# A change to a kernel

A Trainium2 kernel in raw Bass for eight cores. Each change is traced through the code before it is run; then its result is given, and at the end why.

## The inputs

From the reference program:

~~~python
kernel_name = 'mk_adj_resnorm_d2_adj_r2_c2de1d'
~~~

The reference program's inputs, by name, type and shape, before any split over the cores:

~~~text
x: float32 [128, 64, 512]
adj: float32 [64, 64]
L0_gnn_W_lang: float32 [512, 512]
L0_gnn_W_grav: float32 [512, 512]
L0_gnn_W_V: float32 [512, 512]
L0_gnn_W_O: float32 [512, 512]
L0_gnn_gate_logit: float32 []
L0_gnn_log_sigma: float32 []
L1_gnn_bias: float32 [512]
~~~

## The kernel

This version passes the check below. Parts that the changes do not touch are left out, as marked.

~~~python
from contextlib import ExitStack
import concourse.bass as bass
from concourse import mybir
CORES = 8
GRAPHS, NODES, DIM = 128, 64, 512
PART = 128
TOKENS = GRAPHS * NODES // CORES
BLOCK = 512
NB = TOKENS // BLOCK
TPB = BLOCK // PART
TILES = TOKENS // PART
DC = DIM // PART
SQUARE = 32
QUADRANTS = PART // SQUARE
WARM_UP = 8
SMALL_COLS = 2 * NODES + 2
EPS = 1e-8
LN_EPS = 1e-5
LANG, GRAV = 0, 1
Z_FILLS = 2 * DC
M_FILL = NB * Z_FILLS
Y_FILL = M_FILL + DC
OUT_ON_DVE = (7,)
OUT_ON_ACT = tuple(t for t in range(TILES) if t not in OUT_ON_DVE)
STORED_BY_ACT = (6,)
WHOLE_TILES = (6, 7)
LANG_STEPS = ("TURN_A TURN_B SUM_1 SUM_2 SUM_3 SUM_4 SUM_5 SUM_6 SUM_7 SUM WHOLE_A WHOLE DIAG SQ SQ_MAX POSITIVE TURNED "
              "ROWS COLS DEG DEG_MAX DEG_INV FACTOR SCALED").split()
GRAV_STEPS = ("TURN_A TURN_B SUM_1 SUM_2 SUM_3 SUM_4 SUM_5 SUM_6 SUM_7 SUM WHOLE_A WHOLE DIAG SQ TURNED ROWS DIST MASKED "
              "DEG DEG_MAX DEG_INV FACTOR SCALED").split()
K_STEPS = "K_SUM K_TURNED".split()
def build(nc, x, xT, w_langT, w_gravT, w_v, w_oT, small, bias, out):
    fp32, fp32r = mybir.dt.float32, mybir.dt.float32r
    ALU, ACT, AX = mybir.AluOpType, mybir.ActivationFunctionType, mybir.AxisListType
    x_blk = x.rearrange("(s t p) d -> s p t d", t=TPB, p=PART)
    out_tile = out.rearrange("(t p) d -> t p d", p=PART)
    with ExitStack() as ctx:
        def sb(name, shape, dt=fp32):
            return ctx.enter_context(nc.sbuf_tensor(name, shape, dt))
        def sem(name):
            return ctx.enter_context(nc.semaphore(name))
        stage = [sb(f"stage{n}", [PART, DC, DIM]) for n in range(4)]
        lang_raw, hT_raw0, grav_raw, hT_raw1 = stage
        v_raw, o_raw = lang_raw, hT_raw0
        x_in = [grav_raw, hT_raw1]
        o_blk = [v_raw, o_raw]
        def split_pair(name):
            return sb(f"{name}_hi", [PART, DC, DIM], fp32r), sb(f"{name}_lo", [PART, DC, DIM], fp32r)
        lang_hi, lang_lo = split_pair("lang")
        grav_hi, grav_lo = split_pair("grav")
        v_hi, v_lo = split_pair("v")
        o_hi, o_lo = split_pair("o")
        hT_split = [split_pair(f"hT{b}") for b in range(NB)]
        hT_hi, hT_lo = [p[0] for p in hT_split], [p[1] for p in hT_split]
        M_hi, M_lo = lang_hi, lang_lo
        zT = sb("zT", [PART, DC, 2, 2, BLOCK], fp32r)
# ... lines 57 to 63 left out
        S = [sb(f"S{w}", [PART, TPB, NODES]) for w in range(2)]
        D = [sb(f"D{w}", [PART, TPB, NODES]) for w in range(2)]
        scale_turned = [sb(f"scale_turned{w}", [PART, TPB, SQUARE]) for w in range(2)]
        scale_cols = [sb(f"scale_cols{w}", [PART, TPB, NODES]) for w in range(2)]
        K = sb("K", [PART, TPB, NODES])
        K_turned = sb("K_turned", [PART, TPB, NODES])
        KT = sb("KT", [PART, TPB, PART])
# ... lines 71 to 95 left out
        ring = [ctx.enter_context(nc.psum_tensor(f"ring{b}", [PART, BLOCK], fp32)) for b in range(4)]
        gram = [ctx.enter_context(nc.psum_tensor(f"gram{w}", [PART, TPB, 2, PART], fp32)) for w in range(2)]
# ... lines 98 to 107 left out
        def bank_before(n):
            earlier = [m for m in range(n) if m not in (DC, DC + 1) and m % 4 == n % 4]
            return earlier[-1]
        lang_loaded = [sem(f"lang_loaded{c}") for c in range(DC)]
        hT0_loaded = [sem(f"hT0_loaded{c}") for c in range(DC)]
        grav_loaded = [sem(f"grav_loaded{c}") for c in range(DC)]
        hT1_loaded = [sem(f"hT1_loaded{c}") for c in range(DC)]
# ... lines 115 to 131 left out
        lang_step = sem("lang_step")
        grav_step = sem("grav_step")
        k_step = sem("k_step")
# ... lines 135 to 147 left out
        negated = [sem(f"negated{n}") for n in range(2)]
# ... lines 149 to 155 left out
        shifted = sem("shifted")
# ... lines 157 to 159 left out
        HI_HT0, HI_GRAV, HI_HT1 = DC, 2 * DC, 3 * DC
        NEG_C_DONE, SCALARS_DONE = 2, 4
        POOL_CONSTANTS, MASK_DONE, W1_DONE = 3, 6, 8
        def z_number(b, w, j):
            return b * Z_FILLS + w * DC + j
        def gram_number(b, w):
            return 2 * b + w
        def lang_at(b, name):
            return len(LANG_STEPS) * b + LANG_STEPS.index(name) + 1
        def grav_at(b, name):
            return len(GRAV_STEPS) * b + GRAV_STEPS.index(name) + 1
        def k_at(b, name):
            return len(K_STEPS) * b + K_STEPS.index(name) + 1
        def low_square(q, m):
            dst = KT[q * SQUARE:(q + 1) * SQUARE, :, m * SQUARE:(m + 1) * SQUARE]
            src = K_turned[m * SQUARE:(m + 1) * SQUARE, :, q % 2 * SQUARE:(q % 2 + 1) * SQUARE]
            return dst, src
        def scale_square(w, q, m):
            dst = scale_cols[w][q * SQUARE:(q + 1) * SQUARE, :, m % 2 * SQUARE:(m % 2 + 1) * SQUARE]
            return dst, scale_turned[w][m * SQUARE:(m + 1) * SQUARE, :, :]
        block = ctx.enter_context(nc.Block())
        @block.sync
        def _(sp):
# ... lines 183 to 186 left out
            for c in range(DC):
                sp.dma_start(grav_raw[:, c, :], w_gravT[c * PART:(c + 1) * PART, :]).then_inc(grav_loaded[c], 16)
            sp.dma_start(small_in[:, :], small).then_inc(small_loaded, 16)
            for c in range(DC):
                sp.dma_start(hT_raw1[:, c, :], xT[1, c]).then_inc(hT1_loaded[c], 16)
            sp.wait_ge(split_lo, LANG_HT0)
            for c in range(DC):
# ... lines 194 to 200 left out
            for t in range(TILES):
                if t in STORED_BY_ACT:
                    continue
                if t in OUT_ON_DVE:
                    sp.wait_ge(out_ready_dve, OUT_ON_DVE.index(t) + 1)
                else:
                    sp.wait_ge(out_ready, OUT_ON_ACT.index(t) + 1)
                sp.dma_start(out_tile[t], o[t]).then_inc(out_stored, 16)
            sp.wait_ge(out_stored, 16 * TILES)
        @block.tensor
        def _(pe):
# ... lines 212 to 247 left out
            def m_fill(i):
# ... lines 249 to 253 left out
                three_pass(fill_bank(n), [(v_hi[:, k, sl], v_lo[:, k, sl], o_hi[:, k, :], o_lo[:, k, :])
                                          for k in range(DC)], filled)
            def y_fill(t):
                n = Y_FILL + t
                if t >= 2:
                    pe.wait_ge(taken_lo, n - 1)
                b, sl = t // TPB, slice(t % TPB * PART, (t % TPB + 1) * PART)
                for c in range(DC):
                    if t == 0:
                        pe.wait_ge(taken_lo, M_FILL + max(c + 1, 2))
                    pe.matmul(fill_bank(n), hT_hi[b][:, c, sl], M_hi[:, c, :], start=c == 0, stop=False)
                    pe.matmul(fill_bank(n), hT_hi[b][:, c, sl], M_lo[:, c, :], start=False, stop=False)
                    last = pe.matmul(fill_bank(n), hT_lo[b][:, c, sl], M_hi[:, c, :], start=False, stop=c == DC - 1)
                last.then_inc(filled, 1)
            def attend(t):
                b, c, dst = t // TPB, t % TPB, attend_bank[t % 2]
                pe.wait_ge(x_seeded, t + 1)
                if t in WHOLE_TILES:
                    pe.wait_ge(kt_diag, QUADRANTS * (b + 1))
                    pe.wait_ge(kt_off, QUADRANTS * (b + 1))
                    pe.wait_ge(taken_hi, Y_FILL + t + 1)
                    pe.matmul(dst, KT[:, c, :], o[t], start=False, stop=True, skip_group_check=True)\
                        .then_inc(attend_filled, 1)
                    return
                pe.wait_ge(kt_lo_ready, b + 1)
                pe.wait_ge(taken_lo, Y_FILL + t + 1)
                pe.matmul(dst, KT_hi[b][:, c, :], y_hi[t], start=False, stop=False, skip_group_check=True)
                pe.matmul(dst, KT_hi[b][:, c, :], y_lo[t], start=False, stop=False, skip_group_check=True)
                pe.matmul(dst, KT_lo[b][:, c, :], y_hi[t], start=False, stop=True, skip_group_check=True)\
                    .then_inc(attend_filled, 1)
            def mix(t):
                dst = mix_bank[t]
                pe.wait_ge(bias_seeded, t + 1)
                if t in WHOLE_TILES:
                    pe.wait_ge(w1_hi_ready, t + 1)
                    pe.wait_ge(h1_hi_ready, t + 1)
                    pe.matmul(dst, W1_whole[:, WHOLE_TILES.index(t), :], o[t], start=False, stop=True,
                              skip_group_check=True).then_inc(mix_filled, 1)
                    return
                pe.wait_ge(w1_lo_ready, t + 1)
                pe.wait_ge(h1_lo_ready, t + 1)
                pe.matmul(dst, W1_hi[:, t, :], h1_hi[t], start=False, stop=False, skip_group_check=True)
                pe.matmul(dst, W1_lo[:, t, :], h1_hi[t], start=False, stop=False, skip_group_check=True)
                pe.matmul(dst, W1_hi[:, t, :], h1_lo[t], start=False, stop=True, skip_group_check=True)\
                    .then_inc(mix_filled, 1)
            def first_z():
                for k in range(DC):
# ... lines 301 to 306 left out
                    for j in range(DC):
                        sl = slice(j * PART, (j + 1) * PART)
                        pe.matmul(fill_bank(j), lang_hi[:, k, sl], hT_lo[0][:, k, :], start=False, stop=False)
                        last = pe.matmul(fill_bank(j), lang_lo[:, k, sl], hT_hi[0][:, k, :], start=False, stop=k == DC - 1)
                        if k == DC - 1:
                            last.then_inc(filled, 1)
# ... lines 313 to 334 left out
            m_fill(2)
            m_fill(3)
            y_fill(0)
            y_fill(1)
            attend(0)
            y_fill(2)
            attend(1)
            y_fill(3)
            attend(2)
            mix(0)
            y_fill(4)
            attend(3)
            mix(1)
            y_fill(5)
            attend(4)
            mix(2)
            y_fill(6)
            attend(5)
            mix(3)
            y_fill(7)
            attend(6)
            mix(4)
            attend(7)
            mix(5)
            mix(6)
            mix(7)
        @block.scalar
        def _(act):
            def split(raw, hi, c, loaded):
                act.wait_ge(loaded, 16)
                act.activation(hi[:, c, :], raw[:, c, :], ACT.Copy).then_inc(split_hi, 1)
            def take(n, dst):
                act.wait_ge(filled, n + 1)
                act.activation(dst, fill_bank(n), ACT.Copy).then_inc(taken_hi, 1)
            def take_z(b, w, j):
                if b > 0 and j == 0:
                    act.wait_ge(gram_filled, gram_number(b - 1, w) + 1)
                take(z_number(b, w, j), zT[:, j, w, 0, :])
            def take_m(i):
                take(M_FILL + i, M_hi[:, i, :])
            def take_y(t):
                if t == 0:
                    act.wait_ge(gram_filled, 2 * NB)
                take(Y_FILL + t, o[t] if t in WHOLE_TILES else y_hi[t])
            def scale_squares(b, w):
                if w == LANG:
                    act.wait_ge(lang_step, lang_at(b, "TURNED"))
                else:
                    act.wait_ge(grav_step, grav_at(b, "TURNED"))
                for q in range(QUADRANTS):
                    dst, src = scale_square(w, q, q)
                    act.activation(dst, src, ACT.Copy).then_inc(scale_own[w], 1)
            def exponentials(b):
                if b == 0:
                    act.wait_ge(dve_setup, NEG_C_DONE)
                act.wait_ge(grav_step, grav_at(b, "DIST"))
                act.activation(S[GRAV][:, :, :], S[GRAV][:, :, :], ACT.Exp, scale=neg_c[:, 0:1]).then_inc(exp_ready, 1)
            def kt_squares(b):
                if b > 0:
                    act.wait_ge(kt_lo_ready, b)
                act.wait_ge(k_step, k_at(b, "K_TURNED"))
                for q in range(QUADRANTS):
                    dst, src = low_square(q, q)
                    act.activation(dst, src, ACT.Copy).then_inc(kt_diag, 1)
            def kt_high(b):
                act.wait_ge(kt_diag, QUADRANTS * (b + 1))
                act.wait_ge(kt_off, QUADRANTS * (b + 1))
                act.activation(KT_hi[b][:, :, :], KT[:, :, :], ACT.Copy).then_inc(kt_hi_ready, 1)
            def seed_x(t):
                if t % TPB == 0:
                    act.wait_ge(x_loaded[t // TPB], 16)
                if t < 2:
                    act.wait_ge(taken_lo, M_FILL + DC - 2 + t + 1)
                else:
                    act.wait_ge(h1_lo_ready, t - 1)
                act.activation(attend_bank[t % 2], x_tile[t], ACT.Copy).then_inc(x_seeded, 1)
            def seed_bias(t):
                if t == 0:
                    act.wait_ge(bias_loaded, 16)
                    act.wait_ge(lang_step, lang_at(1, "WHOLE"))
                elif t == 2:
                    act.wait_ge(grav_step, grav_at(1, "WHOLE"))
                elif t in (4, 5) and t + 2 not in WHOLE_TILES:
                    act.wait_ge(taken_lo, Y_FILL + t + 3)
                elif t in (4, 5):
                    act.wait_ge(taken_hi, Y_FILL + t + 3)
                elif t >= 6:
                    act.wait_ge(out_ready, OUT_ON_ACT.index(t - 6) + 1)
                act.activation(mix_bank[t], bias_b[:, :], ACT.Copy).then_inc(bias_seeded, 1)
            def h1_high(t):
                dst = o[t] if t in WHOLE_TILES else h1_hi[t]
                act.wait_ge(negated[0], t + 1)
                act.activation(dst, attend_bank[t % 2], ACT.Identity, bias=neg_m[0][:, t:t + 1])\
                    .then_inc(h1_hi_ready, 1)
            def w1_high(t):
                if t == 0:
                    act.wait_ge(pool_setup, W1_DONE)
                dst = W1_whole[:, WHOLE_TILES.index(t), :] if t in WHOLE_TILES else W1_hi[:, t, :]
                act.wait_ge(ln_step[0], t + 1)
                act.activation(dst, W1[:, :], ACT.Copy, scale=rstd[0][:, t:t + 1]).then_inc(w1_hi_ready, 1)
            def out_tile_norm(t):
                act.wait_ge(shifted, t + 1)
                act.activation(o[t], mix_bank[t], ACT.Identity, bias=shift[:, t:t + 1],
                               scale=rstd[1][:, t:t + 1]).then_inc(out_ready, 1)
            def store_tile(t):
                act.wait_ge(out_ready, OUT_ON_ACT.index(t) + 1)
                act.dma_start(out_tile[t], o[t]).then_inc(out_stored, 16)
            def gate_exponentials():
                act.wait_ge(small_loaded, 16)
                act.activation(wtmp[:, 0:1], gate_in, ACT.Exp, scale=-1.0).then_inc(exps_ready, 1)
                act.activation(wtmp[:, 1:2], sigma_in, ACT.Exp, scale=-2.0).then_inc(exps_ready, 1)
            split(hT_raw0, hT_hi[0], 0, hT0_loaded[0])
            split(hT_raw0, hT_hi[0], 1, hT0_loaded[1])
            split(hT_raw0, hT_hi[0], 2, hT0_loaded[2])
            split(hT_raw0, hT_hi[0], 3, hT0_loaded[3])
            split(grav_raw, grav_hi, 0, grav_loaded[0])
            split(grav_raw, grav_hi, 1, grav_loaded[1])
            split(grav_raw, grav_hi, 2, grav_loaded[2])
            gate_exponentials()
            split(grav_raw, grav_hi, 3, grav_loaded[3])
            split(hT_raw1, hT_hi[1], 0, hT1_loaded[0])
            split(hT_raw1, hT_hi[1], 1, hT1_loaded[1])
            take_z(0, LANG, 0)
            take_z(0, LANG, 1)
            take_z(0, LANG, 2)
            take_z(0, LANG, 3)
            split(hT_raw1, hT_hi[1], 2, hT1_loaded[2])
            split(hT_raw1, hT_hi[1], 3, hT1_loaded[3])
            take_z(0, GRAV, 0)
            split(v_raw, v_hi, 0, v_loaded[0])
            split(o_raw, o_hi, 0, o_loaded[0])
            split(v_raw, v_hi, 1, v_loaded[1])
            take_z(0, GRAV, 1)
            split(o_raw, o_hi, 1, o_loaded[1])
            split(v_raw, v_hi, 2, v_loaded[2])
            split(o_raw, o_hi, 2, o_loaded[2])
            split(v_raw, v_hi, 3, v_loaded[3])
            split(o_raw, o_hi, 3, o_loaded[3])
            take_z(0, GRAV, 2)
            take_z(0, GRAV, 3)
            take_z(1, LANG, 0)
            scale_squares(0, LANG)
            take_z(1, LANG, 1)
            take_z(1, LANG, 2)
            scale_squares(0, GRAV)
            take_z(1, LANG, 3)
            exponentials(0)
            take_z(1, GRAV, 0)
            kt_squares(0)
            take_z(1, GRAV, 1)
            kt_high(0)
            take_z(1, GRAV, 2)
            take_z(1, GRAV, 3)
            seed_bias(0)
            seed_bias(1)
            take_m(0)
            scale_squares(1, LANG)
            take_m(1)
            take_m(2)
            seed_bias(2)
            seed_bias(3)
            seed_x(0)
            take_m(3)
            scale_squares(1, GRAV)
            seed_x(1)
            exponentials(1)
            take_y(0)
            take_y(1)
            h1_high(0)
            w1_high(0)
            take_y(2)
            seed_x(2)
            kt_squares(1)
            h1_high(1)
            take_y(3)
            w1_high(1)
            seed_x(3)
            kt_high(1)
            h1_high(2)
            w1_high(2)
            take_y(4)
            seed_x(4)
            h1_high(3)
            w1_high(3)
            take_y(5)
            seed_x(5)
            h1_high(4)
            w1_high(4)
            out_tile_norm(0)
            take_y(6)
            seed_x(6)
            seed_bias(4)
            out_tile_norm(1)
            h1_high(5)
            w1_high(5)
            seed_x(7)
            take_y(7)
            seed_bias(5)
            seed_bias(6)
            h1_high(6)
            w1_high(6)
            seed_bias(7)
            h1_high(7)
            w1_high(7)
            out_tile_norm(2)
            out_tile_norm(3)
            out_tile_norm(4)
            out_tile_norm(5)
            out_tile_norm(6)
            store_tile(6)
        @block.vector
        def _(dve):
            def lang_high(c):
                dve.wait_ge(lang_loaded[c], 16)
                dve.tensor_copy(lang_hi[:, c, :], lang_raw[:, c, :]).then_inc(lang_hi_ready, 1)
# ... lines 550 to 553 left out
            def split(raw, hi, lo, c, n):
                dve.wait_ge(split_hi, n)
                dve.tensor_tensor(lo[:, c, :], raw[:, c, :], hi[:, c, :].bitcast(fp32), ALU.subtract)\
                    .then_inc(split_lo, 1)
            def take(n, hi, lo):
                dve.wait_ge(taken_hi, n + 1)
                dve.tensor_tensor(lo, fill_bank(n), hi.bitcast(fp32), ALU.subtract).then_inc(taken_lo, 1)
            def take_z(b, w, j):
                take(z_number(b, w, j), zT[:, j, w, 0, :], zT[:, j, w, 1, :])
            def take_m(i):
                take(M_FILL + i, M_hi[:, i, :], M_lo[:, i, :])
            def take_y(t):
                take(Y_FILL + t, y_hi[t], y_lo[t])
            def gate_and_width():
                dve.wait_ge(exps_ready, 2)
                dve.tensor_scalar(wtmp[:, 2:3], wtmp[:, 0:1], 1.0, None, ALU.add).then_inc(dve_setup, 1)
                dve.tensor_scalar(neg_c[:, :], wtmp[:, 1:2], -0.5, None, ALU.mult).then_inc(dve_setup, 1)
                dve.wait_ge(dve_setup, 1)
                dve.reciprocal(gain[:, 0:1], wtmp[:, 2:3]).then_inc(dve_setup, 1)
                dve.wait_ge(dve_setup, 3)
                dve.tensor_scalar(gain[:, 1:2], gain[:, 0:1], -1.0, 1.0, ALU.mult, ALU.add).then_inc(dve_setup, 1)
            eye_b = eye.unsqueeze(1).to_broadcast([PART, TPB, NODES])
            mask_t = mask[:, :].unsqueeze(1).to_broadcast([PART, TPB, NODES])
            def over_cols(v):
                return v[:, :].unsqueeze(2).to_broadcast([PART, TPB, NODES])
            step = [lang_step, grav_step]
            at = [lang_at, grav_at]
            def turn_gram(b, w):
                dve.wait_ge(gram_filled, gram_number(b, w) + 1)
                for g in range(2):
                    rows = slice(g * NODES, (g + 1) * NODES)
                    dve.transpose(turned[w][rows, :, :], gram[w][rows, :, 1, rows]).then_inc(step[w], 1)
            def sum_gram(b, w):
                dve.wait_ge(step[w], at[w](b, "TURN_B"))
                for q in range(QUADRANTS):
                    g, rows = q // 2, slice(q * SQUARE, (q + 1) * SQUARE)
                    for c in range(2):
                        mirror = slice((2 * g + c) * SQUARE, (2 * g + c + 1) * SQUARE)
                        cols, turned_cols = slice(c * SQUARE, (c + 1) * SQUARE), slice(
                            q % 2 * SQUARE, (q % 2 + 1) * SQUARE)
                        dve.tensor_tensor(S[w][rows, :, cols], gram[w][rows, :, 0, mirror],
                                          turned[w][mirror, :, turned_cols], ALU.add).then_inc(step[w], 1)
            def whole_gram(b, w):
                dve.wait_ge(step[w], at[w](b, "SUM"))
                for g in range(2):
                    rows = slice(g * NODES, (g + 1) * NODES)
                    dve.tensor_tensor(S[w][rows, :, :], gram[w][rows, :, 1, rows], S[w][rows, :, :], ALU.add)\
                        .then_inc(step[w], 1)
            def diagonal(b, w):
                if b == 0:
                    dve.wait_ge(small_loaded, 16)
                dve.wait_ge(step[w], at[w](b, "WHOLE"))
                dve.tensor_tensor(D[w][:, :, :], S[w][:, :, :], eye_b, ALU.mult).then_inc(step[w], 1)
            def squares(b, w):
                dve.wait_ge(step[w], at[w](b, "DIAG"))
                dve.reduce_sum(scale[w][:, :], D[w][:, :, :], AX.X).then_inc(step[w], 1)
            def turn_scale(b, w):
                dve.transpose(scale_turned[w][:, :, :], scale[w][:, :].unsqueeze(2).to_broadcast([PART, TPB, SQUARE]))\
                    .then_inc(step[w], 1)
            def column_factors(b, w):
                dve.wait_ge(step[w], at[w](b, "TURNED"))
                for q in range(QUADRANTS):
                    dst, src = scale_square(w, q, q ^ 1)
                    dve.tensor_copy(dst, src).then_inc(scale_off[w], 1)
            def columns_ready(b, w):
                dve.wait_ge(scale_off[w], QUADRANTS * (b + 1))
                dve.wait_ge(scale_own[w], QUADRANTS * (b + 1))
            def lang_squares_max(b):
                dve.wait_ge(lang_step, lang_at(b, "SQ"))
                dve.tensor_scalar(sq_max[:, :], scale[LANG][:, :], EPS * EPS, None, ALU.max).then_inc(lang_step, 1)
            def lang_positive(b):
                if b == 0:
                    dve.wait_ge(pool_setup, MASK_DONE)
                dve.wait_ge(lang_step, lang_at(b, "DIAG"))
                dve.scalar_tensor_tensor(S[LANG][:, :, :], S[LANG][:, :, :], 0.0, mask_t, ALU.max, ALU.mult)\
                    .then_inc(lang_step, 1)
            def lang_turn_norms(b):
                dve.wait_ge(rnorm_ready, b + 1)
                turn_scale(b, LANG)
            def lang_rows(b):
                dve.wait_ge(lang_step, lang_at(b, "POSITIVE"))
                dve.tensor_tensor(S[LANG][:, :, :], S[LANG][:, :, :], over_cols(scale[LANG]), ALU.mult)\
                    .then_inc(lang_step, 1)
            def lang_cols(b):
                columns_ready(b, LANG)
                dve.wait_ge(lang_step, lang_at(b, "ROWS"))
                dve.tensor_tensor(S[LANG][:, :, :], S[LANG][:, :, :], scale_cols[LANG][:, :, :], ALU.mult)\
                    .then_inc(lang_step, 1)
            def grav_turn_squares(b):
                dve.wait_ge(grav_step, grav_at(b, "SQ"))
                turn_scale(b, GRAV)
            def grav_rows(b):
                dve.scalar_tensor_tensor(S[GRAV][:, :, :], S[GRAV][:, :, :], -2.0, over_cols(scale[GRAV]),
                                         ALU.mult, ALU.add).then_inc(grav_step, 1)
            def grav_distance(b):
                columns_ready(b, GRAV)
                dve.wait_ge(grav_step, grav_at(b, "ROWS"))
                dve.tensor_tensor(S[GRAV][:, :, :], scale_cols[GRAV][:, :, :], S[GRAV][:, :, :], ALU.add)\
                    .then_inc(grav_step, 1)
            def grav_masked(b):
                dve.wait_ge(exp_ready, b + 1)
                dve.scalar_tensor_tensor(S[GRAV][:, :, :], S[GRAV][:, :, :], 1.0, mask_t, ALU.min, ALU.mult)\
                    .then_inc(grav_step, 1)
            def degrees(b, w):
                dve.wait_ge(step[w], at[w](b, ("COLS", "MASKED")[w]))
                dve.reduce_sum(deg[w][:, :], S[w][:, :, :], AX.X).then_inc(step[w], 1)
            def degrees_max(b, w):
                dve.wait_ge(step[w], at[w](b, "DEG"))
                dve.tensor_scalar(deg[w][:, :], deg[w][:, :], EPS, None, ALU.max).then_inc(step[w], 1)
            def degrees_inverse(b, w):
                dve.wait_ge(step[w], at[w](b, "DEG_MAX"))
                dve.reciprocal(deg[w][:, :], deg[w][:, :]).then_inc(step[w], 1)
            def row_factors(b, w):
                if b == 0:
                    dve.wait_ge(dve_setup, SCALARS_DONE)
                dve.wait_ge(step[w], at[w](b, "DEG_INV"))
                dve.tensor_scalar(deg[w][:, :], deg[w][:, :], gain[:, w:w + 1], None, ALU.mult).then_inc(step[w], 1)
            def scale_kernel(b, w):
                dve.wait_ge(step[w], at[w](b, "FACTOR"))
                dve.tensor_tensor(S[w][:, :, :], S[w][:, :, :], over_cols(deg[w]), ALU.mult).then_inc(step[w], 1)
            def sum_kernels(b):
                dve.wait_ge(lang_step, lang_at(b, "SCALED"))
                dve.wait_ge(grav_step, grav_at(b, "SCALED"))
                dve.tensor_tensor(K[:, :, :], S[LANG][:, :, :], S[GRAV][:, :, :], ALU.add).then_inc(k_step, 1)
            def turn_weights(b):
                dve.wait_ge(k_step, k_at(b, "K_SUM"))
                if b > 0:
                    dve.wait_ge(kt_diag, QUADRANTS * b)
                dve.transpose(K_turned[:, :, :], K[:, :, :]).then_inc(k_step, 1)
            def kt_squares(b):
                if b > 0:
                    dve.wait_ge(kt_hi_ready, b)
                dve.wait_ge(k_step, k_at(b, "K_TURNED"))
                for q in range(QUADRANTS):
                    dst, src = low_square(q, q ^ 1)
                    dve.tensor_copy(dst, src).then_inc(kt_off, 1)
            def kt_low(b):
                dve.wait_ge(kt_hi_ready, b + 1)
                dve.tensor_tensor(KT_lo[b][:, :, :], KT[:, :, :], KT_hi[b][:, :, :].bitcast(fp32), ALU.subtract)\
                    .then_inc(kt_lo_ready, 1)
            def residual_sums(t):
                dve.wait_ge(attend_filled, t + 1)
                dve.bn_stats(st[0][:, t, :], attend_bank[t % 2]).then_inc(sums[0], 1)
            def mix_sums(t):
                dve.wait_ge(mix_filled, t + 1)
                dve.bn_stats(st[1][:, t, :], mix_bank[t]).then_inc(sums[1], 1)
            def mean_variance(n, t):
                dve.wait_ge(sums[n], t + 1)
                dve.bn_aggr(mv[n][:, t, :], st[n][:, t, :]).then_inc(moments[n], 1)
            def negate_mean(n, t):
                dve.wait_ge(moments[n], t + 1)
                dve.tensor_scalar(neg_m[n][:, t:t + 1], mv[n][:, t, 0:1], -1.0, None, ALU.mult)\
                    .then_inc(negated[n], 1)
            def guard_variance(n, t):
                dve.wait_ge(moments[n], t + 1)
                dve.tensor_scalar(var_e[n][:, t:t + 1], mv[n][:, t, 1:2], LN_EPS, None, ALU.add)\
                    .then_inc(guarded[n], 1)
            def h1_low(t):
                dve.wait_ge(h1_hi_ready, t + 1)
                dve.scalar_tensor_tensor(h1_lo[t], attend_bank[t % 2], neg_m[0][:, t:t + 1], h1_hi[t].bitcast(fp32),
                                         ALU.add, ALU.subtract).then_inc(h1_lo_ready, 1)
            def w1_low(t):
                dve.wait_ge(w1_hi_ready, t + 1)
                dve.scalar_tensor_tensor(W1_lo[:, t, :], W1[:, :], rstd[0][:, t:t + 1], W1_hi[:, t, :].bitcast(fp32),
                                         ALU.mult, ALU.subtract).then_inc(w1_lo_ready, 1)
            def out_tile_norm(t):
                dve.wait_ge(ln_step[1], t + 1)
                dve.tensor_scalar(o[t], mix_bank[t], mv[1][:, t, 0:1], rstd[1][:, t:t + 1],
                                  ALU.subtract, ALU.mult).then_inc(out_ready_dve, 1)
            lang_high(0)
            lang_low(0)
            split(hT_raw0, hT_hi[0], hT_lo[0], 0, 1)
            lang_high(1)
            lang_low(1)
            split(hT_raw0, hT_hi[0], hT_lo[0], 1, 2)
            lang_high(2)
            lang_low(2)
            split(hT_raw0, hT_hi[0], hT_lo[0], 2, 3)
            lang_high(3)
            lang_low(3)
            split(hT_raw0, hT_hi[0], hT_lo[0], 3, 4)
            split(grav_raw, grav_hi, grav_lo, 0, HI_HT0 + 1)
            split(grav_raw, grav_hi, grav_lo, 1, HI_HT0 + 2)
            split(grav_raw, grav_hi, grav_lo, 2, HI_HT0 + 3)
            gate_and_width()
            split(grav_raw, grav_hi, grav_lo, 3, HI_HT0 + 4)
            take_z(0, LANG, 0)
            take_z(0, LANG, 1)
            take_z(0, LANG, 2)
            take_z(0, LANG, 3)
            take_z(0, GRAV, 0)
            take_z(0, GRAV, 1)
            turn_gram(0, LANG)
            sum_gram(0, LANG)
            take_z(0, GRAV, 2)
            whole_gram(0, LANG)
            diagonal(0, LANG)
            squares(0, LANG)
            take_z(0, GRAV, 3)
            lang_squares_max(0)
            lang_positive(0)
            lang_turn_norms(0)
            column_factors(0, LANG)
            take_z(1, LANG, 0)
            turn_gram(0, GRAV)
            sum_gram(0, GRAV)
            take_z(1, LANG, 1)
            whole_gram(0, GRAV)
            diagonal(0, GRAV)
            squares(0, GRAV)
            take_z(1, LANG, 2)
            grav_turn_squares(0)
            column_factors(0, GRAV)
            grav_rows(0)
            grav_distance(0)
            take_z(1, LANG, 3)
            lang_rows(0)
            grav_masked(0)
            lang_cols(0)
            degrees(0, GRAV)
            degrees(0, LANG)
            take_z(1, GRAV, 0)
            degrees_max(0, LANG)
            degrees_max(0, GRAV)
            degrees_inverse(0, LANG)
            degrees_inverse(0, GRAV)
            row_factors(0, LANG)
            row_factors(0, GRAV)
            scale_kernel(0, LANG)
            scale_kernel(0, GRAV)
            sum_kernels(0)
            turn_weights(0)
            kt_squares(0)
            turn_gram(1, LANG)
            take_z(1, GRAV, 1)
            kt_low(0)
            sum_gram(1, LANG)
            take_z(1, GRAV, 2)
            whole_gram(1, LANG)
            take_z(1, GRAV, 3)
            diagonal(1, LANG)
            squares(1, LANG)
            lang_squares_max(1)
            lang_positive(1)
            take_m(0)
            lang_turn_norms(1)
            column_factors(1, LANG)
            turn_gram(1, GRAV)
            sum_gram(1, GRAV)
            take_m(1)
            whole_gram(1, GRAV)
            take_m(2)
            diagonal(1, GRAV)
            squares(1, GRAV)
            grav_turn_squares(1)
            column_factors(1, GRAV)
            take_m(3)
            grav_rows(1)
            grav_distance(1)
            lang_rows(1)
            lang_cols(1)
            grav_masked(1)
            take_y(0)
            degrees(1, LANG)
            degrees(1, GRAV)
            degrees_max(1, LANG)
            degrees_max(1, GRAV)
            degrees_inverse(1, LANG)
            degrees_inverse(1, GRAV)
            row_factors(1, LANG)
            row_factors(1, GRAV)
            scale_kernel(1, LANG)
            scale_kernel(1, GRAV)
            take_y(1)
            residual_sums(0)
            mean_variance(0, 0)
            negate_mean(0, 0)
            guard_variance(0, 0)
            sum_kernels(1)
            turn_weights(1)
            h1_low(0)
            take_y(2)
            w1_low(0)
            residual_sums(1)
            mean_variance(0, 1)
            negate_mean(0, 1)
            guard_variance(0, 1)
            kt_squares(1)
            h1_low(1)
            take_y(3)
            w1_low(1)
            residual_sums(2)
            mean_variance(0, 2)
            negate_mean(0, 2)
            guard_variance(0, 2)
            kt_low(1)
            mix_sums(0)
            h1_low(2)
            take_y(4)
            w1_low(2)
            residual_sums(3)
            mean_variance(0, 3)
            negate_mean(0, 3)
            guard_variance(0, 3)
            mean_variance(1, 0)
            mix_sums(1)
            h1_low(3)
            w1_low(3)
            guard_variance(1, 0)
            take_y(5)
            residual_sums(4)
            mean_variance(0, 4)
            negate_mean(0, 4)
            guard_variance(0, 4)
            negate_mean(1, 0)
            mean_variance(1, 1)
            guard_variance(1, 1)
            mix_sums(2)
            h1_low(4)
            w1_low(4)
            negate_mean(1, 1)
            mean_variance(1, 2)
            residual_sums(5)
            mean_variance(0, 5)
            negate_mean(0, 5)
            guard_variance(0, 5)
            mix_sums(3)
            guard_variance(1, 2)
            mean_variance(1, 3)
            negate_mean(1, 2)
            guard_variance(1, 3)
            h1_low(5)
            w1_low(5)
            negate_mean(1, 3)
            residual_sums(6)
            mean_variance(0, 6)
            guard_variance(0, 6)
            negate_mean(0, 6)
            mix_sums(4)
            residual_sums(7)
            mean_variance(0, 7)
            guard_variance(0, 7)
            negate_mean(0, 7)
            mix_sums(5)
            mean_variance(1, 4)
            mix_sums(6)
            guard_variance(1, 4)
            mean_variance(1, 5)
            negate_mean(1, 4)
            guard_variance(1, 5)
            mean_variance(1, 6)
            negate_mean(1, 5)
            guard_variance(1, 6)
            negate_mean(1, 6)
            mix_sums(7)
            mean_variance(1, 7)
            guard_variance(1, 7)
            out_tile_norm(7)
        @block.gpsimd
        def _(pool):
            def split(raw, hi, lo, c, n):
                pool.wait_ge(split_hi, n + 1)
                pool.tensor_tensor(lo[:, c, :], raw[:, c, :], hi[:, c, :].bitcast(fp32), ALU.subtract)\
                    .then_inc(split_lo_pool, 1)
            def masks_and_mix_weights():
                pool.wait_ge(pool_setup, POOL_CONSTANTS)
                pool.wait_ge(small_loaded, 16)
                pool.tensor_tensor(mask[:, :], adj_in, eye, ALU.mult).then_inc(pool_setup, 1)
                pool.tensor_tensor(adj2[:, :], adj_in, adj_in, ALU.mult).then_inc(pool_setup, 1)
                pool.wait_ge(pool_setup, POOL_CONSTANTS + 2)
                pool.tensor_tensor(mask[:, :], adj_in, mask[:, :], ALU.subtract).then_inc(pool_setup, 1)
                for g in range(2):
                    rows = slice(g * NODES, (g + 1) * NODES)
                    pool.wait_ge(pool_setup, POOL_CONSTANTS + 3 + g)
                    pool.tensor_tensor(W1[rows, rows], adj2[rows, :], eye[rows, :], ALU.add).then_inc(pool_setup, 1)
                pool.wait_ge(pool_setup, W1_DONE)
            def inverse_norms(b):
                pool.wait_ge(lang_step, lang_at(b, "SQ_MAX"))
                pool.tensor_tensor(scale[LANG][:, :], sq_max[:, :], minus_half[:, :], ALU.pow).then_inc(rnorm_ready, 1)
            def inverse_deviation(n, t):
                sl = slice(t, t + 1)
                pool.wait_ge(guarded[n], t + 1)
                pool.tensor_tensor(rstd[n][:, sl], var_e[n][:, sl], minus_half[:, 0:1], ALU.pow)\
                    .then_inc(ln_step[n], 1)
            def out_shift(t):
                sl = slice(t, t + 1)
                pool.wait_ge(negated[1], t + 1)
                pool.wait_ge(ln_step[1], t + 1)
                pool.tensor_tensor(shift[:, sl], neg_m[1][:, sl], rstd[1][:, sl], ALU.mult).then_inc(shifted, 1)
            pool.memset(KT[:, :, :], 0.0).then_inc(pool_setup, 1)
            pool.memset(W1[:, :], 0.0).then_inc(pool_setup, 1)
            pool.memset(minus_half[:, :], -0.5).then_inc(pool_setup, 1)
            masks_and_mix_weights()
            split(hT_raw1, hT_hi[1], hT_lo[1], 0, HI_GRAV + 0)
            split(hT_raw1, hT_hi[1], hT_lo[1], 1, HI_GRAV + 1)
            split(hT_raw1, hT_hi[1], hT_lo[1], 2, HI_GRAV + 2)
            split(hT_raw1, hT_hi[1], hT_lo[1], 3, HI_GRAV + 3)
            split(v_raw, v_hi, v_lo, 0, HI_HT1 + 0)
            split(o_raw, o_hi, o_lo, 0, HI_HT1 + 1)
# ... lines 953 to 956 left out
            split(v_raw, v_hi, v_lo, 3, HI_HT1 + 6)
            split(o_raw, o_hi, o_lo, 3, HI_HT1 + 7)
            inverse_norms(0)
            inverse_norms(1)
            inverse_deviation(0, 0)
            inverse_deviation(0, 1)
            inverse_deviation(0, 2)
            inverse_deviation(0, 3)
            inverse_deviation(1, 0)
            inverse_deviation(0, 4)
            out_shift(0)
            inverse_deviation(1, 1)
            out_shift(1)
            inverse_deviation(0, 5)
            inverse_deviation(1, 2)
            inverse_deviation(1, 3)
            out_shift(2)
            out_shift(3)
            inverse_deviation(0, 6)
            inverse_deviation(0, 7)
            inverse_deviation(1, 4)
            inverse_deviation(1, 5)
            out_shift(4)
            inverse_deviation(1, 6)
            out_shift(5)
            out_shift(6)
            inverse_deviation(1, 7)
def kernel(x, adj, L0_gnn_W_lang, L0_gnn_W_grav, L0_gnn_W_V, L0_gnn_W_O, L0_gnn_gate_logit,
           L0_gnn_log_sigma, L1_gnn_bias):
    import numpy as np
    import concourse.bacc as bacc
    from concourse.bass_utils import run_bass_kernel_spmd
    x = np.ascontiguousarray(x).reshape(CORES, TOKENS, DIM)
    xT = np.ascontiguousarray(x.reshape(CORES, NB, BLOCK, DC, PART).transpose(0, 1, 3, 4, 2))
    two = PART // NODES
    scalars = [np.full((PART, 1), np.asarray(v).reshape(()), dtype=np.float32)
               for v in (L0_gnn_gate_logit, L0_gnn_log_sigma)]
    shared = {
        "w_langT": np.ascontiguousarray(np.asarray(L0_gnn_W_lang).T),
        "w_gravT": np.ascontiguousarray(np.asarray(L0_gnn_W_grav).T),
        "w_v": np.ascontiguousarray(L0_gnn_W_V),
        "w_oT": np.ascontiguousarray(np.asarray(L0_gnn_W_O).T),
        "small": np.concatenate([np.tile(np.eye(NODES, dtype=np.float32), (two, 1)), np.tile(np.asarray(adj), (two, 1)),
                                 *scalars], axis=1),
        "bias": np.ascontiguousarray(L1_gnn_bias).reshape(1, DIM),
    }
    arrays = [{"x": x[c], "xT": xT[c], **shared} for c in range(CORES)]
    nc = bacc.Bacc("TRN2", target_bir_lowering=False, num_devices=1)
    aps = {n: nc.dram_tensor(n, a.shape, mybir.dt.from_np(a.dtype), kind="ExternalInput").ap()
           for n, a in arrays[0].items()}
    aps["out"] = nc.dram_tensor("out", (TOKENS, DIM), mybir.dt.float32, kind="ExternalOutput").ap()
    build(nc, **aps)
    res = run_bass_kernel_spmd(nc, arrays, core_ids=list(range(CORES)))
    return np.concatenate([res.results[c]["out"] for c in range(CORES)]).reshape(GRAPHS, NODES, DIM)
~~~

## The check

Each version is built for the chip and then run in the instruction-level simulator with its race detector on. The run must end, and the outputs must be finite and agree with the reference within bounds. A version can fail by a data race, a semaphore race, a deadlock, NaN or inf, wrong values, a read of memory that it has not written, or a refusal by the build. The simulator fills memory that was never written with NaN and refuses most reads of bytes that still belong to an earlier tile. The race detector takes semaphore waits and drains, with what follows from them, as order. Queue order serves between TensorE's matmuls and transposes, except in the row-tile case below; on another engine it does not order a compute instruction's write after an earlier compute instruction's read, whatever the distance. It also counts as data races, when nothing orders them, two engines on one PSUM bank and 32-partition quadrant, reads included; two matmuls from different row tiles of one tiling mode into one bank and quadrant; and two Pool instructions in which different Q7 cores both read or both write the same 16 partitions, the cores being counted from each operand's start partition. A wait on an engine's compute instruction covers its earlier compute instructions. Most reads of SBUF or PSUM bytes last written under another tensor's name are refused, padding included.

## Change 1, to the kernel above

~~~diff
--- before.py
+++ after.py
@@ -20,7 +20,7 @@
 Z_FILLS = 2 * DC
 M_FILL = NB * Z_FILLS
 Y_FILL = M_FILL + DC
-OUT_ON_DVE = (7,)
+OUT_ON_DVE = (2, 3, 7)
 OUT_ON_ACT = tuple(t for t in range(TILES) if t not in OUT_ON_DVE)
 STORED_BY_ACT = (6,)
 WHOLE_TILES = (6, 7)
@@ -341,20 +341,20 @@
             attend(1)
             y_fill(3)
             attend(2)
-            mix(0)
             y_fill(4)
             attend(3)
+            mix(0)
+            y_fill(5)
             mix(1)
-            y_fill(5)
+            mix(2)
             attend(4)
-            mix(2)
-            y_fill(6)
             attend(5)
             mix(3)
+            y_fill(6)
             y_fill(7)
             attend(6)
+            attend(7)
             mix(4)
-            attend(7)
             mix(5)
             mix(6)
             mix(7)
@@ -450,14 +450,14 @@
             split(grav_raw, grav_hi, 0, grav_loaded[0])
             split(grav_raw, grav_hi, 1, grav_loaded[1])
             split(grav_raw, grav_hi, 2, grav_loaded[2])
+            split(grav_raw, grav_hi, 3, grav_loaded[3])
             gate_exponentials()
-            split(grav_raw, grav_hi, 3, grav_loaded[3])
-            split(hT_raw1, hT_hi[1], 0, hT1_loaded[0])
-            split(hT_raw1, hT_hi[1], 1, hT1_loaded[1])
             take_z(0, LANG, 0)
             take_z(0, LANG, 1)
             take_z(0, LANG, 2)
             take_z(0, LANG, 3)
+            split(hT_raw1, hT_hi[1], 0, hT1_loaded[0])
+            split(hT_raw1, hT_hi[1], 1, hT1_loaded[1])
             split(hT_raw1, hT_hi[1], 2, hT1_loaded[2])
             split(hT_raw1, hT_hi[1], 3, hT1_loaded[3])
             take_z(0, GRAV, 0)
@@ -476,17 +476,17 @@
             scale_squares(0, LANG)
             take_z(1, LANG, 1)
             take_z(1, LANG, 2)
+            take_z(1, LANG, 3)
             scale_squares(0, GRAV)
-            take_z(1, LANG, 3)
+            take_z(1, GRAV, 0)
             exponentials(0)
-            take_z(1, GRAV, 0)
-            kt_squares(0)
             take_z(1, GRAV, 1)
-            kt_high(0)
             take_z(1, GRAV, 2)
-            take_z(1, GRAV, 3)
             seed_bias(0)
             seed_bias(1)
+            kt_squares(0)
+            take_z(1, GRAV, 3)
+            kt_high(0)
             take_m(0)
             scale_squares(1, LANG)
             take_m(1)
@@ -500,16 +500,16 @@
             exponentials(1)
             take_y(0)
             take_y(1)
+            kt_squares(1)
             h1_high(0)
+            take_y(2)
             w1_high(0)
-            take_y(2)
+            kt_high(1)
             seed_x(2)
-            kt_squares(1)
             h1_high(1)
             take_y(3)
             w1_high(1)
             seed_x(3)
-            kt_high(1)
             h1_high(2)
             w1_high(2)
             take_y(4)
@@ -518,26 +518,24 @@
             w1_high(3)
             take_y(5)
             seed_x(5)
+            out_tile_norm(0)
             h1_high(4)
+            h1_high(5)
             w1_high(4)
-            out_tile_norm(0)
+            seed_x(6)
+            w1_high(5)
             take_y(6)
-            seed_x(6)
+            seed_x(7)
             seed_bias(4)
             out_tile_norm(1)
-            h1_high(5)
-            w1_high(5)
-            seed_x(7)
             take_y(7)
             seed_bias(5)
             seed_bias(6)
+            seed_bias(7)
             h1_high(6)
             w1_high(6)
-            seed_bias(7)
             h1_high(7)
             w1_high(7)
-            out_tile_norm(2)
-            out_tile_norm(3)
             out_tile_norm(4)
             out_tile_norm(5)
             out_tile_norm(6)
@@ -735,8 +733,8 @@
             split(grav_raw, grav_hi, grav_lo, 0, HI_HT0 + 1)
             split(grav_raw, grav_hi, grav_lo, 1, HI_HT0 + 2)
             split(grav_raw, grav_hi, grav_lo, 2, HI_HT0 + 3)
+            split(grav_raw, grav_hi, grav_lo, 3, HI_HT0 + 4)
             gate_and_width()
-            split(grav_raw, grav_hi, grav_lo, 3, HI_HT0 + 4)
             take_z(0, LANG, 0)
             take_z(0, LANG, 1)
             take_z(0, LANG, 2)
@@ -752,160 +750,160 @@
             take_z(0, GRAV, 3)
             lang_squares_max(0)
             lang_positive(0)
-            lang_turn_norms(0)
-            column_factors(0, LANG)
             take_z(1, LANG, 0)
             turn_gram(0, GRAV)
+            lang_turn_norms(0)
             sum_gram(0, GRAV)
             take_z(1, LANG, 1)
             whole_gram(0, GRAV)
+            column_factors(0, LANG)
+            take_z(1, LANG, 2)
             diagonal(0, GRAV)
+            lang_rows(0)
             squares(0, GRAV)
-            take_z(1, LANG, 2)
+            lang_cols(0)
             grav_turn_squares(0)
+            grav_rows(0)
+            take_z(1, LANG, 3)
             column_factors(0, GRAV)
-            grav_rows(0)
+            degrees(0, LANG)
             grav_distance(0)
-            take_z(1, LANG, 3)
-            lang_rows(0)
+            degrees_max(0, LANG)
+            degrees_inverse(0, LANG)
+            take_z(1, GRAV, 0)
             grav_masked(0)
-            lang_cols(0)
+            row_factors(0, LANG)
             degrees(0, GRAV)
-            degrees(0, LANG)
-            take_z(1, GRAV, 0)
-            degrees_max(0, LANG)
+            scale_kernel(0, LANG)
             degrees_max(0, GRAV)
-            degrees_inverse(0, LANG)
+            turn_gram(1, LANG)
             degrees_inverse(0, GRAV)
-            row_factors(0, LANG)
             row_factors(0, GRAV)
-            scale_kernel(0, LANG)
+            sum_gram(1, LANG)
+            take_z(1, GRAV, 1)
             scale_kernel(0, GRAV)
+            whole_gram(1, LANG)
+            take_z(1, GRAV, 2)
             sum_kernels(0)
+            diagonal(1, LANG)
             turn_weights(0)
+            squares(1, LANG)
             kt_squares(0)
-            turn_gram(1, LANG)
-            take_z(1, GRAV, 1)
-            kt_low(0)
-            sum_gram(1, LANG)
-            take_z(1, GRAV, 2)
-            whole_gram(1, LANG)
-            take_z(1, GRAV, 3)
-            diagonal(1, LANG)
-            squares(1, LANG)
             lang_squares_max(1)
             lang_positive(1)
+            take_z(1, GRAV, 3)
+            kt_low(0)
+            lang_turn_norms(1)
+            lang_rows(1)
             take_m(0)
-            lang_turn_norms(1)
             column_factors(1, LANG)
             turn_gram(1, GRAV)
+            lang_cols(1)
             sum_gram(1, GRAV)
             take_m(1)
             whole_gram(1, GRAV)
+            degrees(1, LANG)
             take_m(2)
             diagonal(1, GRAV)
+            degrees_max(1, LANG)
             squares(1, GRAV)
+            degrees_inverse(1, LANG)
             grav_turn_squares(1)
+            grav_rows(1)
             column_factors(1, GRAV)
             take_m(3)
-            grav_rows(1)
+            row_factors(1, LANG)
             grav_distance(1)
-            lang_rows(1)
-            lang_cols(1)
+            scale_kernel(1, LANG)
             grav_masked(1)
             take_y(0)
-            degrees(1, LANG)
             degrees(1, GRAV)
-            degrees_max(1, LANG)
             degrees_max(1, GRAV)
-            degrees_inverse(1, LANG)
             degrees_inverse(1, GRAV)
-            row_factors(1, LANG)
             row_factors(1, GRAV)
-            scale_kernel(1, LANG)
             scale_kernel(1, GRAV)
+            sum_kernels(1)
             take_y(1)
             residual_sums(0)
+            turn_weights(1)
             mean_variance(0, 0)
             negate_mean(0, 0)
             guard_variance(0, 0)
-            sum_kernels(1)
-            turn_weights(1)
+            kt_squares(1)
+            residual_sums(1)
             h1_low(0)
             take_y(2)
+            mean_variance(0, 1)
             w1_low(0)
-            residual_sums(1)
-            mean_variance(0, 1)
             negate_mean(0, 1)
             guard_variance(0, 1)
-            kt_squares(1)
+            kt_low(1)
             h1_low(1)
             take_y(3)
+            residual_sums(2)
             w1_low(1)
-            residual_sums(2)
             mean_variance(0, 2)
             negate_mean(0, 2)
             guard_variance(0, 2)
-            kt_low(1)
-            mix_sums(0)
             h1_low(2)
+            residual_sums(3)
+            w1_low(2)
+            mean_variance(0, 3)
             take_y(4)
-            w1_low(2)
-            residual_sums(3)
-            mean_variance(0, 3)
             negate_mean(0, 3)
             guard_variance(0, 3)
+            mix_sums(0)
             mean_variance(1, 0)
-            mix_sums(1)
             h1_low(3)
             w1_low(3)
+            take_y(5)
+            mix_sums(1)
             guard_variance(1, 0)
-            take_y(5)
+            negate_mean(1, 0)
             residual_sums(4)
+            residual_sums(5)
             mean_variance(0, 4)
+            mean_variance(0, 5)
             negate_mean(0, 4)
+            negate_mean(0, 5)
             guard_variance(0, 4)
-            negate_mean(1, 0)
+            guard_variance(0, 5)
             mean_variance(1, 1)
-            guard_variance(1, 1)
             mix_sums(2)
             h1_low(4)
+            h1_low(5)
+            guard_variance(1, 1)
             w1_low(4)
             negate_mean(1, 1)
             mean_variance(1, 2)
-            residual_sums(5)
-            mean_variance(0, 5)
-            negate_mean(0, 5)
-            guard_variance(0, 5)
             mix_sums(3)
+            w1_low(5)
             guard_variance(1, 2)
             mean_variance(1, 3)
-            negate_mean(1, 2)
             guard_variance(1, 3)
-            h1_low(5)
-            w1_low(5)
-            negate_mean(1, 3)
+            out_tile_norm(2)
+            out_tile_norm(3)
             residual_sums(6)
             mean_variance(0, 6)
+            residual_sums(7)
             guard_variance(0, 6)
             negate_mean(0, 6)
             mix_sums(4)
-            residual_sums(7)
             mean_variance(0, 7)
+            mean_variance(1, 4)
             guard_variance(0, 7)
             negate_mean(0, 7)
             mix_sums(5)
-            mean_variance(1, 4)
+            guard_variance(1, 4)
+            negate_mean(1, 4)
+            mean_variance(1, 5)
+            guard_variance(1, 5)
+            negate_mean(1, 5)
             mix_sums(6)
-            guard_variance(1, 4)
-            mean_variance(1, 5)
-            negate_mean(1, 4)
-            guard_variance(1, 5)
             mean_variance(1, 6)
-            negate_mean(1, 5)
             guard_variance(1, 6)
+            mix_sums(7)
             negate_mean(1, 6)
-            mix_sums(7)
             mean_variance(1, 7)
             guard_variance(1, 7)
             out_tile_norm(7)
@@ -963,22 +961,20 @@
             inverse_deviation(0, 2)
             inverse_deviation(0, 3)
             inverse_deviation(1, 0)
+            out_shift(0)
             inverse_deviation(0, 4)
-            out_shift(0)
+            inverse_deviation(0, 5)
             inverse_deviation(1, 1)
             out_shift(1)
-            inverse_deviation(0, 5)
             inverse_deviation(1, 2)
             inverse_deviation(1, 3)
-            out_shift(2)
-            out_shift(3)
             inverse_deviation(0, 6)
             inverse_deviation(0, 7)
             inverse_deviation(1, 4)
+            out_shift(4)
             inverse_deviation(1, 5)
-            out_shift(4)
+            out_shift(5)
             inverse_deviation(1, 6)
-            out_shift(5)
             out_shift(6)
             inverse_deviation(1, 7)
 def kernel(x, adj, L0_gnn_W_lang, L0_gnn_W_grav, L0_gnn_W_V, L0_gnn_W_O, L0_gnn_gate_logit,
~~~

### Trace

1. Hunks in order.
 - `OUT_ON_DVE` becomes (2, 3, 7): `OUT_ON_ACT`, `out_ready`, `out_ready_dve`.
 - PE tail: `mix`, `attend`, `y_fill` reordered.
 - ACT start: `gate_exponentials` after the last grav split, two hT1 splits after four `take_z`.
 - ACT middle: `seed_bias(0)`, `seed_bias(1)` before `kt_squares(0)`; `kt_high` moved.
 - ACT tail: `kt_squares(1)`, `h1_high(5)`, `seed_x(6)`, `seed_x(7)`, `seed_bias(7)` moved; `out_tile_norm(2)` and `(3)` dropped.
 - DVE: gate moved; the lang and grav chains of both blocks interleaved (`S`, `K`, `deg`, step semaphores); tail reordered; `negate_mean(1, 2)` and `(1, 3)` dropped, `out_tile_norm(2)` and `(3)` added.
 - Pool: `out_shift(2)` and `(3)` dropped, others moved.

2. Store indices. `OUT_ON_ACT` is (0, 1, 4, 5, 6). SP waits `out_ready` 1, 2, 3, 4 for tiles 0, 1, 4, 5, and `out_ready_dve` 1, 2, 3 for tiles 2, 3, 7. `seed_bias(7)` wants `OUT_ON_ACT.index(1) + 1` = 2. These follow the tuple and agree.

3. PE tail. Could `mix(2)` ahead of `attend(4)` block? It needs `h1_lo_ready` 3 and `w1_lo_ready` 3, whose DVE producers sit before `residual_sums(4)`. `attend(5)` needs `seed_x(5)`, which waits for `h1_lo_ready` 4. `y_fill(6)` waits for `taken_lo` Y_FILL + 5, from `take_y(4)`. `mix(3)` needs only tile 3. No cycle appears. fill_bank is left out, so its bank map is not judged.

4. ACT start and middle. The `split_hi` order stays hT0, grav, hT1, v/o, so Pool's 9 for hT1 still fits. `seed_bias(0)` waits for lang WHOLE of block 1; DVE reaches `whole_gram(1, LANG)` without needing ACT's `kt_squares(0)`. This closes.

5. DVE step counts. Lang block 0 increments in the order SQ_MAX, POSITIVE, TURNED, ROWS, COLS, DEG to SCALED, as `LANG_STEPS` lists; grav keeps its own order. `grav_rows` has no wait, but `grav_turn_squares` just before it waits for SQ.

6. Does `S[LANG]` of block 0 survive until `sum_kernels(0)`? `S = [sb(f"S{w}", ...) for w in range(2)]` has one buffer per kind, none per block. The new order is `scale_kernel(0, LANG)`, `turn_gram(1, LANG)`, `sum_gram(1, LANG)`, `take_z(1, GRAV, 1)`, `scale_kernel(0, GRAV)`, `whole_gram(1, LANG)`, `take_z(1, GRAV, 2)`, `sum_kernels(0)`. `sum_gram` writes all of `S[LANG]` and `whole_gram` rewrites it in place. Thus `sum_kernels(0)` adds block 1's raw gram: wrong values.

7. Is that read ordered? `sum_kernels(0)` waits for `lang_at(0, "SCALED")` = 24 and `grav_at(0, "SCALED")` = 23. The grav wait covers `scale_kernel(0, GRAV)` and everything before it, so `sum_gram`. `whole_gram(1, LANG)` increments `lang_step` to 35 and 36, and no wait before the read asks for those. The intervening `take_z` waits only on ACT's `taken_hi`, and ACT takes that tile before `seed_bias(0)`. Could its PE fill hide a wait on WHOLE? The earlier order had this `take_z` before `whole_gram(1, LANG)` on DVE, where such a wait would have locked. So write and read have no semaphore path. The Trainium skill states that the DRAIN after every VectorE op does not make a same-engine read after write safe; it also measured one intervening op removing the staleness on silicon, but the detector is described as taking waits and drains.

8. Later writers: `lang_positive(1)` rewrites `S[LANG]` after waiting for DIAG of block 1, incremented after `sum_kernels(0)`, so that write is ordered.

9. Counts of the dropped calls. `negated[1]` now gets increments for tiles 0, 1, 4, 5, 6: five. `out_shift(4)` waits for `negated[1]` 5, met after `negate_mean(1, 6)`. `out_shift(5)` waits for 6, which never comes. `shifted` stops at 3, while ACT's `out_tile_norm(4)` wants 5. `inverse_deviation(1, 7)` sits behind the stuck Pool, so DVE's `out_tile_norm(7)` waits for ever, and so does SP. A certain hang.

10. DVE `out_tile_norm(2)` and `(3)` wait for `ln_step[1]` 3 and 4; Pool issues all eight in order, so both are met.

11. Weighing: the unordered pair on `S[LANG]` comes in block 0's kernel sum, long before the Pool stall at the tail. The wrong sum shows only if the run ends. The forecast is a data race first, with the hang as the close second should the detector accept the one-instruction gap.

Verdict before the run: it fails with a data race (chance of passing: 2 in 100).

### Result

The version failed with a data race.

~~~text
RaceCondition: Single-core race (core 0)
READ(S0) without proper synchronization with prior op WRITE(S0) which is DVE instruction #100, but this READ is only synchronized with DVE instructions through #99.
Prior Instruction I-1063 : DVE TensorTensor wait:S[lang_step]>=34 out=[dt.float32@S0_set:[[256, 64], [1, 256]]] in=[dt.float32@gram0_set+128:[[1024, 64], [256, 4], [1, 64]], dt.float32@S0_set:[[256, 64], [1, 256]]] op=AluOpType.add  update:S[lang_step]++1
Current Instruction I-1069 : DVE TensorTensor wait:S[grav_step]>=23 out=[dt.float32@K_set:[[256, 128], [1, 256]]] in=[dt.float32@S0_set:[[256, 128], [1, 256]], dt.float32@S1_set:[[256, 128], [1, 256]]] op=AluOpType.add  update:S[k_step]++1
~~~

## Trying a fix

Steps 6 and 7 found it: WRITE(S0), DVE #100 waiting for `lang_step` 34, is `whole_gram(1, LANG)`'s first half; READ(S0), waiting for `grav_step` 23, is `sum_kernels(0)`. The repair needs the read first, with a wait before `sum_gram(1, LANG)`. Step 9's counts are mended too.

~~~diff
--- before.py
+++ after.py
@@ -434,5 +434,5 @@
                 act.activation(dst, W1[:, :], ACT.Copy, scale=rstd[0][:, t:t + 1]).then_inc(w1_hi_ready, 1)
             def out_tile_norm(t):
-                act.wait_ge(shifted, t + 1)
+                act.wait_ge(shifted, OUT_ON_ACT.index(t) + 1)
                 act.activation(o[t], mix_bank[t], ACT.Identity, bias=shift[:, t:t + 1],
                                scale=rstd[1][:, t:t + 1]).then_inc(out_ready, 1)
@@ -780,12 +780,12 @@
             degrees_inverse(0, GRAV)
             row_factors(0, GRAV)
-            sum_gram(1, LANG)
             take_z(1, GRAV, 1)
             scale_kernel(0, GRAV)
+            sum_kernels(0)
+            turn_weights(0)
+            sum_gram(1, LANG)
+            take_z(1, GRAV, 2)
             whole_gram(1, LANG)
-            take_z(1, GRAV, 2)
-            sum_kernels(0)
             diagonal(1, LANG)
-            turn_weights(0)
             squares(1, LANG)
             kt_squares(0)
@@ -936,5 +936,5 @@
             def out_shift(t):
                 sl = slice(t, t + 1)
-                pool.wait_ge(negated[1], t + 1)
+                pool.wait_ge(negated[1], OUT_ON_ACT.index(t) + 1)
                 pool.wait_ge(ln_step[1], t + 1)
                 pool.tensor_tensor(shift[:, sl], neg_m[1][:, sl], rstd[1][:, sl], ALU.mult).then_inc(shifted, 1)
~~~

`turn_weights(0)` waits for K_SUM, so block 1's first write of `S[LANG]` follows the read in `sum_kernels(0)`. `whole_gram(1, LANG)` still precedes `take_z(1, GRAV, 3)` and `kt_low(0)`, so `seed_bias(0)` cannot lock ACT against DVE. The indexed waits ask for 1 to 5, which the five remaining `negate_mean(1, t)` and `out_shift(t)` calls supply in that order. The remaining risk is the reordered tail over buffers whose declarations are left out; a pass is likely. Chance of passing: 85 in 100.

The patched version passed the check.

The run confirms the patched version in the simulator; it was not run on a chip. The order is cured: the sum now reads block 0's `S[LANG]`, and `turn_weights(0)` supplies the wait before the overwrite. It gives up the place of `sum_gram(1, LANG)` ahead of `scale_kernel(0, GRAV)` and that of `whole_gram(1, LANG)` ahead of `sum_kernels(0)`. Both still come before `kt_squares(0)` and `kt_low(0)`, and `turn_gram(1, LANG)` stays early. No run tested the hunks apart, so the two indexed waits rest on the recount.

## Why change 1 failed

The deciding rule comes from the check: only waits and drains, with what follows from them, count as order here, and queue order on VectorE does not. Before the change, `sum_kernels(0)` and `turn_weights(0)`, with its wait for K_SUM, stood ahead of `sum_gram(1, LANG)`. A wait alone would keep the wrong sum. A chip would be harmed: by the code, `sum_gram(1, LANG)` has already destroyed the operand (not run).

The trace in hindsight. Steps 6 and 7 decided it, and both hold on a recount.

Step 10 is false in "Pool issues all eight in order". Pool sticks at `out_shift(5)`, so only six `inverse_deviation(1, …)` are issued; counts 3 and 4 are still met.

Step 11's "one-instruction gap" fits only the second half of `whole_gram`, with a `take_z` between it and the read. The reported write is the first half, with two instructions between it and the read. The report counts the read as synchronized only through instruction #99, so instructions in between gave no order.

Step 9's hang holds on a recount (five `negated[1]` increments, six wanted) but no run showed it. The patched version lacks it, because both waits use `OUT_ON_ACT.index(t) + 1`.

Step 3 left the bank map open, since `fill_bank` is left out.

To carry over. When a reorder interleaves two blocks that share one buffer, check that the old block's last reader is issued, and covered by a wait or an explicit drain, before the new block's first write. When per-tile calls are dropped, recount every wait that used the tile number as its count.
